# A change to a kernel

A Trainium2 kernel in raw Bass. Each change is traced through the code before it is run; then its result is given, and at the end why.

## The inputs

From the reference program:

~~~python
kernel_name = 'mk_dlrm_tower_d1_rec_r8_baf3f6'
~~~

The reference program's inputs, by name, type and shape:

~~~text
dense_ctx: float32 [512, 16]
ids: int32 [512, 39]
tbl_0: float32 [125000, 16]
tbl_1: float32 [1250, 16]
tbl_2: float32 [125000, 16]
tbl_3: float32 [125000, 16]
tbl_4: float32 [1000, 16]
tbl_5: float32 [1000, 16]
tbl_6: float32 [1000, 16]
tbl_7: float32 [12500, 16]
tbl_8: float32 [125000, 16]
tbl_9: float32 [125000, 16]
tbl_10: float32 [125000, 16]
tbl_11: float32 [1000, 16]
tbl_12: float32 [1250, 16]
tbl_13: float32 [12500, 16]
tbl_14: float32 [125000, 16]
tbl_15: float32 [125000, 16]
tbl_16: float32 [1000, 16]
tbl_17: float32 [1250, 16]
tbl_18: float32 [12500, 16]
tbl_19: float32 [1250, 16]
tbl_20: float32 [1250, 16]
tbl_21: float32 [1250, 16]
tbl_22: float32 [12500, 16]
tbl_23: float32 [125000, 16]
tbl_24: float32 [12500, 16]
tbl_25: float32 [12500, 16]
tbl_26: float32 [1000, 16]
tbl_27: float32 [1250, 16]
tbl_28: float32 [1000, 16]
tbl_29: float32 [12500, 16]
tbl_30: float32 [1000, 16]
tbl_31: float32 [1000, 16]
tbl_32: float32 [125000, 16]
tbl_33: float32 [125000, 16]
tbl_34: float32 [1000, 16]
tbl_35: float32 [1250, 16]
tbl_36: float32 [125000, 16]
tbl_37: float32 [12500, 16]
tbl_38: float32 [12500, 16]
W_top1: float32 [272, 512]
b_top1: float32 [512]
W_top2: float32 [512, 256]
b_top2: float32 [256]
W_top3: float32 [256, 1]
L0_rec_W0: float32 [128, 1521]
L0_rec_W1: float32 [128, 4992]
~~~

## The kernel

This version passes the check below. Parts that the changes do not touch are left out, as marked.

~~~python
from contextlib import ExitStack
import numpy as np
import concourse.bass as bass
from concourse import mybir
F32 = mybir.dt.float32
F32R = mybir.dt.float32r
I32 = mybir.dt.int32
ALU = mybir.AluOpType
ACT = mybir.ActivationFunctionType
P = 128
B, F, D, H = 512, 39, 16, 128
M1, M2, DENSE = 512, 256, 16
TILES = B // P
CB = 512 // D
COLS = P // CB
ALL = TILES * COLS
NG, GB = 4, 8
GF = F + 1
CHUNKS = 6
LEFT = F * (F + 1) // 2 - CHUNKS * P
STEPS = 4
SLOTS = COLS * STEPS
END = ALL * STEPS
SIZES = [125000, 1250, 125000, 125000, 1000, 1000, 1000, 12500, 125000, 125000, 125000, 1000, 1250, 12500,
         125000, 125000, 1000, 1250, 12500, 1250, 1250, 1250, 12500, 125000, 12500, 12500, 1000, 1250, 1000,
         12500, 1000, 1000, 125000, 125000, 1000, 1250, 125000, 12500, 12500]
ROWS_A, SPAN_A = 1000, 8
KEYS_A = ROWS_A // SPAN_A
NS = 8
NL = F - NS
WIDE = [NL + 1] + [NL] * (TILES - 1)
FIELDS_A = [f for f in range(F) if SIZES[f] == ROWS_A][0:NS]
ORDER = [f for f in range(F) if f not in FIELDS_A] + FIELDS_A
WA = SPAN_A * D
LOOKUPS = sum(WIDE)
PER_COL = WIDE[0] // COLS
LAST = STEPS - 1
E = B - P
LROWS = 96
LO = 64
ROWS = LO + F
SEL_ROWS = 112
BUFS = 3
DIRECT = BUFS
PER = P // WIDE[0]
MARKS = 2 + SPAN_A + 1
PIECES = [(t, f) for t in range(TILES) for f in range(WIDE[t] - NL, NS)]
G_START = [14, 14, 14, 12]
G_SPREAD = [(0, 2), (2, 3), (3, 5), (5, 6), (6, 8), (8, 10), (10, 11), (11, 13), (13, 14), (14, 16)]
G_DENSE = [(i, i + 2) for i in range(0, 16, 2)]
G_STEPS = [G_SPREAD, G_SPREAD, G_DENSE, G_DENSE[0:4]]
Z_STEPS = 5
LATE_COLS = 6
def base_fields():
    extra = list(range(LEFT, LEFT + P - 3 * F))
    return [p % 32 for p in range(96)] + [32 + (p % 7) for p in range(21)] + extra
def pair_tables():
    base = base_fields()
    want = [CHUNKS * base.count(v) + (v < LEFT) for v in range(F)]
    out = [{v} | {(v + s) % F for s in range(1, F // 2 + 1)} for v in range(F)]
    while True:
        over = [v for v in range(F) if len(out[v]) > want[v]]
        if not over:
            break
        came, queue = {over[0]: None}, [over[0]]
# ... lines 66 to 76 left out
    left = {v: sorted(out[v] - {v})[0] for v in range(LEFT)}
    rest = {v: sorted(out[v] - ({left[v]} if v in left else set())) for v in range(F)}
    partner = [[rest[base[p]].pop(0) for p in range(P)] for _ in range(CHUNKS)]
    return partner, left
def base_step(k):
    return STEPS * (k - 1) + (1 if k <= LATE_COLS else 0)
def split_step(k):
    return base_step(k) - (1 if k <= LATE_COLS else 2)
BASE_AT = {base_step(k): k for k in range(1, ALL)}
SPLIT_X_AT = {split_step(k): k for k in range(1, ALL)}
TURN_AT = {STEPS * (k + 1) + (1 if k + 2 <= LATE_COLS else 0): k for k in range(ALL)}
def t_uses():
    uses = [("base", 0)]
    for n in range(END + 1):
        if n in BASE_AT:
            uses.append(("base", BASE_AT[n]))
        if n in TURN_AT:
            uses.append(("xT", TURN_AT[n]))
    return uses
T_USES = t_uses()
def t_count(use):
    return T_USES.index(use) + 1
def lookups_of(k):
    t, c = divmod(k, COLS)
    first = sum(WIDE[0:t])
    return first + c * PER_COL, first + min((c + 1) * PER_COL, WIDE[t])
def rows_at(t):
    return sum(WIDE[0:t]) * P * D
SPLITS = {10: (0, 0, P), 26: (1, 0, P), 42: (2, 0, P), 54: (3, 0, P // 2), 58: (3, P // 2, P)}
HOT_AT = {2: 2, 6: 3}
def splits_done(t, p):
    return list(SPLITS.values()).index((t, p, P if t < TILES - 1 or p > 0 else P // 2)) + 1
def grams(n):
    for t in range(TILES):
        i = n - t * SLOTS - G_START[t]
        if 0 <= i < len(G_STEPS[t]):
            return [t * SLOTS + g for g in range(*G_STEPS[t][i])]
    return []
def layer2_at(n):
    for t in range(TILES - 1):
        i = n - t * SLOTS - G_START[t] - len(G_STEPS[t])
        if 0 <= i < Z_STEPS:
            return t, i * F // Z_STEPS, (i + 1) * F // Z_STEPS
    return None
def z_tile(n):
    for t in range(TILES - 1):
        if n == t * SLOTS + G_START[t] + len(G_STEPS[t]) + Z_STEPS:
            return t
    return None
def build(nc, small_ids, ids, keys, tables_a, marks, dense3, sel, ident, w0a, w0b, w1, wt1, wt1d3, wt2, wt3, b1,
          b2, tables, out):
    ctx = ExitStack()
    with ctx:
        def sb(name, shape, dt=F32):
            return ctx.enter_context(nc.sbuf_tensor(name, shape, dt))
        def ps(name, shape):
            return ctx.enter_context(nc.psum_tensor(name, shape, F32))
        def sem(name):
            return ctx.enter_context(nc.semaphore(name))
        rows_dram = nc.dram_tensor("rows_dram", (LOOKUPS, P, D), F32, kind="Internal")
        small_dram = nc.dram_tensor("small_dram", (B, NS, D), F32, kind="Internal")
        e_dram = nc.dram_tensor("e_dram", (B, D, 2 * GF), F32, kind="Internal")
        ids_sb = sb("ids_sb", [P, 2 * LOOKUPS], I32)
        index_sb = sb("index_sb", [P, LOOKUPS], I32)
        rows_sb = sb("rows_sb", [P, LOOKUPS, D])
        rows_hi = sb("rows_hi", [P, PER_COL, D], F32R)
        rows_lo = sb("rows_lo", [P, PER_COL, D], F32R)
        x_f = sb("x_f", [F, BUFS, 512])
        embT = sb("embT", [ROWS, 2, 512], F32R)
        emb_rows = sb("emb_rows", [P, WIDE[0] * D])
        emb_small = sb("emb_small", [P, TILES, NS * D])
        emb_split = sb("emb_split", [P, D, 2 * GF])
        sel_r = sb("sel_r", [SEL_ROWS, (CHUNKS + 2) * P], F32R)
# ... lines 150 to 157 left out
        x1_sb = sb("x1_sb", [P, 2, 512])
        x1T_hi = sb("x1T_hi", [P, COLS, NG, H], F32R)
        x1T_lo = sb("x1T_lo", [P, COLS, NG, H], F32R)
        e_diag = [sb(f"e_diag{i}", [P, GB, NG, 2 * GF], F32R) for i in range(COLS)]
        gram_sb = sb("gram_sb", [P, GF, P])
        z1T = sb("z1T", [P, B])
# ... lines 164 to 170 left out
        b2_sb = sb("b2_sb", [P, M2 // P])
        marks_sb = sb("marks_sb", [P, MARKS + NS])
        small_ids_sb = sb("small_ids_sb", [P, len(PIECES)], I32)
        place = sb("place", [P, len(PIECES)], I32)
# ... lines 175 to 183 left out
        prod_lo_flat = prod_lo[:, :, :, :].rearrange("p s a n -> p (s a n)")
        hot = [prod_lo_flat[0:KEYS_A, 0:NS * P], prod_lo_flat[0:KEYS_A, NS * P:2 * NS * P],
               x1T_hi_flat[0:KEYS_A, 2 * 512:], x1T_hi_flat[0:KEYS_A, 2 * 512:]]
        apart = x1T_lo_flat[0:KEYS_A, 2 * 512:]
        w0a_sb = prod[:, 0, :, :].rearrange("p a n -> p (a n)")[:, 0:(CHUNKS + 1) * H]
        w0b_sb = prod[:, 1, :, :].rearrange("p a n -> p (a n)")[:, 0:(CHUNKS + 1) * H]
# ... lines 190 to 194 left out
        def four_of_e(x):
            return x.rearrange("p s a n -> p (s a n)")[:, 0:4 * E].rearrange("p (k n) -> p k n", n=E)
# ... lines 197 to 205 left out
        sel_ps = [ps(f"sel_ps{i}", [P, 2, 512]) for i in range(2)]
        xt_pair = ps("xt_ps", [P, 2, 512])
        x1_ps, t_ps = xt_pair[:, 0, :], xt_pair[:, 1, :]
        gz_pair = ps("gz_ps", [P, 2, 512])
        gz_ps = [gz_pair[:, i, :] for i in range(2)]
        z_ps = gz_ps[1]
        h1_ps = [sel_ps[m // 2][:, m % 2, 0:E] for m in range(M1 // P)]
        h2_ps = [x1_ps[:, 0:E], sel_ps[0][:, 0, 0:E]]
        y_ps = sel_ps[0][0:1, 1, :]
        h1_late_ps, h2_late_ps = sel_ps[1][:, 0, :], sel_ps[1][:, 1, 0:M2]
        ids_in = sem("ids_in")
        index_ready = sem("index_ready")
        consts_in = sem("consts_in")
        dense_in = sem("dense_in")
        w1_in = sem("w1_in")
        tower_in = sem("tower_in")
        keys_in = sem("keys_in")
        small_a_in = sem("small_a_in")
        looked_up = [sem(f"looked_up{k}") for k in range(ALL)]
        small_stored = [sem(f"small_stored{t}") for t in range(TILES)]
        rows_stored = [sem(f"rows_stored{k}") for k in range(ALL)]
        x_in = [sem(f"x_in{i}") for i in range(BUFS)]
        x_small_in = [sem(f"x_small_in{i}") for i in range(BUFS)]
        rows_hi_done = sem("rows_hi_done")
        rows_lo_done = sem("rows_lo_done")
        x_hi_done = sem("x_hi_done")
        x_lo_done = sem("x_lo_done")
        emb_in = sem("emb_in")
        pick_ready = sem("pick_ready")
        keys_ready = sem("keys_ready")
        spread_done = sem("spread_done")
        hot_first_done = sem("hot_first_done")
        hot_done = sem("hot_done")
        apart_done = sem("apart_done")
        found_done = sem("found_done")
        picked_done = sem("picked_done")
        small_done = sem("small_done")
        sel_ready = sem("sel_ready")
        w0_sum = sem("w0_sum")
        w0_hi_done = sem("w0_hi_done")
        w0_ready = sem("w0_ready")
        diag_zero = sem("diag_zero")
        emb_hi_done = sem("emb_hi_done")
# ... lines 249 to 258 left out
        x1_taken = sem("x1_taken")
        diag_in = [sem(f"diag_in{i}") for i in range(COLS)]
        g_done = sem("g_done")
        g_taken = sem("g_taken")
# ... lines 263 to 282 left out
        block = ctx.enter_context(nc.Block())
        @block.sync
        def _(sp):
            def store_small(t):
                first = WIDE[t] - NL
                sp.wait_ge(small_done, t + 1)
                sp.dma_start(small_dram[t * P:(t + 1) * P, first:, :],
                             emb_small[:, t, first * D:].rearrange("p (f d) -> p f d", d=D)).then_inc(small_stored[t], 16)
            def store_rows(k):
                first, end = lookups_of(k)
                sp.wait_ge(looked_up[k], 16 * (end - first))
                sp.dma_start(rows_dram[first:end, :, :].rearrange("l p d -> p l d"), rows_sb[:, first:end, :]
                             ).then_inc(rows_stored[k], 16)
            def load_small(k):
                t, cols = k // COLS, slice(k * CB, (k + 1) * CB)
                if k >= BUFS:
                    sp.wait_ge(x_lo_done, k - BUFS + 1)
                sp.wait_ge(small_stored[t], 16)
                sp.dma_start(x_f[WIDE[t]:F, k % BUFS, :].rearrange("f (s d) -> f s d", d=D),
                             small_dram[cols, WIDE[t] - NL:, :].rearrange("s f d -> f s d")
                             ).then_inc(x_small_in[k % BUFS], 16)
            def load_x(k):
                t, c = divmod(k, COLS)
                n = WIDE[t]
                sp.wait_ge(rows_stored[k], 16)
                for f0, f1 in ((0, 16), (16, n)):
                    rows = bass.AP(rows_dram, rows_at(t) + (c * CB * n + f0) * D, [[D, f1 - f0], [n * D, CB], [1, D]])
                    sp.dma_start(x_f[f0:f1, k % BUFS, :].rearrange("f (s d) -> f s d", d=D), rows
                                 ).then_inc(x_in[k % BUFS], 16)
            def load_emb(t, p0, p1):
                n = WIDE[t]
                for k in range(t * COLS + p0 // CB, t * COLS + p1 // CB):
                    sp.wait_ge(rows_stored[k], 16)
                if t > 0:
                    sp.wait_ge(emb_lo_done, 2 * t)
                rows = bass.AP(rows_dram, rows_at(t) + p0 * n * D, [[n * D, p1 - p0], [1, n * D]])
                sp.dma_start(emb_rows[p0:p1, 0:n * D], rows).then_inc(emb_in, 16)
            def store_emb(t, p0, p1):
                sp.wait_ge(emb_lo_done, 2 * splits_done(t, p0))
                sp.dma_start(e_dram[t * P + p0:t * P + p1, :, :], emb_split[p0:p1, :, :]).then_inc(emb_stored, 16)
            def diagonals(t, c):
                sp.wait_ge(emb_stored, 16 * splits_done(t, c * CB // (P // 2) * (P // 2) if t == TILES - 1 else 0))
                if t == 0:
                    sp.wait_ge(diag_zero, c + 1)
                else:
                    sp.wait_ge(g_done, (t - 1) * SLOTS + NG * (c + 1))
                for k in range(GB):
                    rows = e_dram[t * P + c * CB:t * P + (c + 1) * CB, :, :].rearrange("(g k) d f -> k d g f", k=GB)
                    sp.dma_start(e_diag[c][k * D:(k + 1) * D, k, :, :].bitcast(F32), rows[k, :, :, :]
                                 ).then_inc(diag_in[c], 16)
            def bring(k):
                store_rows(k)
                load_small(k)
                load_x(k)
            def load_w1(i):
                sp.dma_start(w1_sb[:, i * 13:(i + 1) * 13, :], w1[:, i * 13:(i + 1) * 13, :]).then_inc(w1_in, 16)
            sp.dma_start(ids_sb[:, :], ids).then_inc(ids_in, 16)
            sp.dma_start(keys_sb, keys).then_inc(keys_in, 16)
            sp.dma_start(marks_sb[:, :], marks).then_inc(keys_in, 16)
            sp.dma_start(small_a, tables_a).then_inc(small_a_in, 16)
            sp.dma_start(small_ids_sb[:, :], small_ids).then_inc(keys_in, 16)
            sp.dma_start(w0a_sb, w0a).then_inc(consts_in, 16)
            sp.dma_start(w0b_sb, w0b).then_inc(consts_in, 16)
            sp.dma_start(sel_sb, sel).then_inc(consts_in, 16)
            sp.dma_start(ident_sb[:, :], ident).then_inc(consts_in, 16)
            store_small(0)
            load_small(0)
            store_small(1)
            store_rows(0)
            load_small(1)
            sp.dma_start(dense3_sb, dense3).then_inc(dense_in, 16)
            sp.dma_start(wt1d3_sb, wt1d3).then_inc(dense_in, 16)
            load_small(2)
            load_w1(0)
            store_rows(1)
# ... lines 358 to 368 left out
            store_small(3)
            for t in range(TILES - 1):
                k = COLS * (t + 1)
                if t > 0:
                    bring(k)
# ... lines 374 to 378 left out
                bring(k + 1)
                if t == TILES - 2:
                    load_emb(t + 1, 0, P // 2)
                diagonals(t, 2)
                diagonals(t, 3)
                bring(k + 2)
                bring(k + 3)
                if t == TILES - 2:
                    store_emb(t + 1, 0, P // 2)
                    diagonals(t + 1, 0)
                load_emb(t + 1, P // 2 if t == TILES - 2 else 0, P)
            diagonals(TILES - 1, 1)
            store_emb(TILES - 1, P // 2, P)
            diagonals(TILES - 1, 2)
            diagonals(TILES - 1, 3)
            sp.wait_ge(y_done, 1)
            sp.dma_start(out, y_sb).then_inc(y_out, 16)
            sp.wait_ge(y_out, 16)
        @block.gpsimd
        def _(pool):
            pool.wait_ge(index_ready, 1)
            for k in range(ALL):
                for i in range(*lookups_of(k)):
                    pool.indirect_dma_start(
                        rows_sb[:, i, :], None, tables,
                        bass.IndirectOffsetOnAxis(ap=index_sb[:, i:i + 1], axis=0),
                    ).then_inc(looked_up[k], 16)
        @block.tensor
        def _(pe):
            def selector(c):
                return sel_r[0:ROWS, c * P:(c + 1) * P]
            def t_turn(use):
                if use != T_USES[0]:
                    pe.wait_ge(t_free, t_count(use) - 1)
            def base_rows(k):
                t_turn(("base", k))
                if k == 0:
                    pe.wait_ge(sel_ready, 1)
                pe.wait_ge(x_lo_done, k + 1)
                nc.tensor.matmul(t_ps, selector(0), embT[:, k % 2, :], start=True, stop=True).then_inc(t_full, 1)
            def transpose_x1(k):
                t_turn(("xT", k))
                pe.wait_ge(x1_taken, k + 1)
                for g in range(NG):
                    mm = nc.tensor.transpose(t_ps[:, g * P:(g + 1) * P], x1_sb[:, k % 2, g * P:(g + 1) * P],
                                             ident_sb[:, :])
                mm.then_inc(t_full, 1)
            def partners(n):
                k, s = divmod(n, STEPS)
                if n >= 2:
                    pe.wait_ge(mult_done, n - 1)
                if s < LAST:
                    for a in range(2):
                        mm = nc.tensor.matmul(sel_ps[s % 2][:, a, :], selector(1 + 2 * s + a), embT[:, k % 2, :],
                                              start=True, stop=True)
                else:
                    mm = nc.tensor.matmul(sel_ps[s % 2][0:LROWS, 0, :], selector(1 + CHUNKS)[:, 0:LROWS],
                                          embT[:, k % 2, :], start=True, stop=True)
                mm.then_inc(sel_done, 1)
            def main(n):
                k, s = divmod(n, STEPS)
                if n == 0:
                    pe.wait_ge(w0_ready, 1)
# ... lines 442 to 469 left out
            def layer2(t, j0, j1):
                if j0 == 0:
                    pe.wait_ge(g_taken, (t + 1) * SLOTS)
                    if t == 0:
                        pe.wait_ge(w1_in, 3 * 16)
                for j in range(j0, j1):
                    mm = nc.tensor.matmul(z_ps[:, 0:P], w1_sb[:, j, :], gram_sb[:, j, :],
                                          start=(j == 0), stop=(j == F - 1))
                if j1 == F:
                    mm.then_inc(z_done, 1)
# ... lines 480 to 493 left out
            def tower2(m):
                if m == 0:
                    pe.wait_ge(wt_ready, 2)
                    pe.wait_ge(x1_taken, ALL)
                cols = slice(m * P, (m + 1) * P)
                for k in range(M1 // P):
                    pe.wait_ge(h1_lo_done, k + 1)
                    nc.tensor.matmul(h2_ps[m], wt2_hi[:, k, cols], h1_hi[:, k, :], start=(k == 0), stop=False)
                    nc.tensor.matmul(h2_ps[m], wt2_hi[:, k, cols], h1_lo[:, k, :], start=False, stop=False)
                    mm = nc.tensor.matmul(h2_ps[m], wt2_lo[:, k, cols], h1_hi[:, k, :], start=False,
                                          stop=(k == M1 // P - 1))
                mm.then_inc(h2_ps_done, 1)
            def eighth(pair, f):
                return pair[:, f // 4, f % 4 * P:(f % 4 + 1) * P]
            def spread(t, pair):
                if t == 0:
                    pe.wait_ge(pick_ready, 1)
                    pe.wait_ge(keys_ready, 3)
                elif t > 1:
                    pe.wait_ge(picked_done, t if t == 3 else 1)
                for f in range(WIDE[t] - NL, NS):
                    row = pick_r[:, f:f + 1].to_broadcast([NS, KEYS_A])
                    mm = nc.tensor.matmul(eighth(pair, f)[0:KEYS_A, :], row, keys_r[:, t * P:(t + 1) * P],
                                          start=True, stop=True)
                mm.then_inc(spread_done, 1)
            def find(t, pair):
                if t == 0:
                    pe.wait_ge(hot_first_done, 1)
                    pe.wait_ge(small_a_in, 16)
                else:
                    pe.wait_ge(hot_done, t)
                for f in range(WIDE[t] - NL, NS):
                    mm = nc.tensor.matmul(eighth(pair, f), hot[t][:, f * P:(f + 1) * P].bitcast(F32),
                                          small_a[0:KEYS_A, f * WA:(f + 1) * WA], start=True, stop=True)
                mm.then_inc(found_done, 1)
            def keep_busy(times, n):
                for _ in range(times):
                    nc.tensor.matmul(sel_ps[1][:, 0, 0:n], small_a[0:KEYS_A, 0:P], small_a[0:KEYS_A, 0:n],
                                     start=True, stop=True)
            spread(0, sel_ps[0])
# ... lines 534 to 541 left out
            for n in range(END):
                k, s = divmod(n, STEPS)
                if n in BASE_AT:
                    base_rows(BASE_AT[n])
# ... lines 546 to 565 left out
            for i in range(60, 64):
                gram(i)
                if i % 2 == 1:
                    tower1(i // 2 - 28)
            layer2(TILES - 1, 0, F)
            pe.wait_ge(tower_in, 5 * 16)
            tower2(0)
            pe.wait_ge(z_taken, 2 * TILES)
            for m in range(M1 // P):
                o = h1_late_ps[:, m * P:(m + 1) * P]
# ... lines 576 to 582 left out
                for k in range(M1 // P):
                    pe.wait_ge(h1_late_done, k + 1)
                    mm = nc.tensor.matmul(h2_late_ps[:, m * P:(m + 1) * P], wt2_sb[:, k, m * P:(m + 1) * P],
                                          h1_late[:, k, :], start=(k == 0), stop=(k == M1 // P - 1))
            mm.then_inc(h2_late_ps_done, 1)
            for k in range(M2 // P):
                pe.wait_ge(h2_done, k + 1)
                nc.tensor.matmul(y_ps[:, 0:E], wt3_sb[:, k:k + 1], h2[:, k, :],
                                 start=(k == 0), stop=(k == M2 // P - 1))
            for k in range(M2 // P):
                pe.wait_ge(h2_late_done, k + 1)
                mm = nc.tensor.matmul(y_ps[:, E:B], wt3_sb[:, k:k + 1], h2_late[:, k, :],
                                      start=(k == 0), stop=(k == M2 // P - 1))
            mm.then_inc(y_ps_done, 1)
        @block.scalar
        def _(act):
            def copy(o, i):
                return nc.scalar.activation(o, i, ACT.Copy)
            def split_x(k):
                if k >= 2:
                    act.wait_ge(sel_done, STEPS * (k - 1))
                if k < DIRECT:
                    act.wait_ge(looked_up[k], 16 * PER_COL)
                    if k > 0:
                        act.wait_ge(rows_lo_done, k)
                    copy(rows_hi[:, :, :], rows_sb[:, k * PER_COL:(k + 1) * PER_COL, :]).then_inc(rows_hi_done, 1)
                    act.wait_ge(rows_hi_done, k + 1)
                    to = embT[0:WIDE[0], k % 2, :].rearrange("f (l j d) -> f l j d", j=PER, d=D)
                    for j in range(PER):
                        copy(to[:, :, j, :], rows_hi[j * WIDE[0]:(j + 1) * WIDE[0], :, :].bitcast(F32))
                    act.wait_ge(x_small_in[k % BUFS], 16 * (k // BUFS + 1))
                    copy(embT[WIDE[0]:F, k % 2, :], x_f[WIDE[0]:F, k % BUFS, :]).then_inc(x_hi_done, 1)
                else:
                    act.wait_ge(x_small_in[k % BUFS], 16 * (k // BUFS + 1))
                    act.wait_ge(x_in[k % BUFS], 2 * 16 * (k // BUFS))
                    copy(embT[0:F, k % 2, :], x_f[:, k % BUFS, :]).then_inc(x_hi_done, 1)
            def split_emb(t, p0, p1):
                n, rows = WIDE[t], slice(p0, p1)
                act.wait_ge(emb_in, 16 * splits_done(t, p0))
                if t > 0:
                    act.wait_ge(emb_stored, 16 * t)
                copy(emb_split[rows, :, 0:n].bitcast(F32R), emb_rows[rows, 0:n * D].rearrange("p (f d) -> p d f", d=D)
                     ).then_inc(emb_hi_done, 1)
                act.wait_ge(small_done, t + 1)
                copy(emb_split[rows, :, n:F].bitcast(F32R),
                     emb_small[rows, t, (n - NL) * D:].rearrange("p (f d) -> p d f", d=D)).then_inc(emb_hi_done, 1)
            def take_base(k):
                act.wait_ge(t_full, t_count(("base", k)))
                if k >= 2:
                    act.wait_ge(mult_done, STEPS * (k - 1))
                copy(base_sb[:, k % 2, :], t_ps).then_inc(t_free, 1)
            def take_x1T(k):
                act.wait_ge(t_full, t_count(("xT", k)))
                copy(x1T_hi[:, k % COLS, :, :].rearrange("p n h -> p (n h)"), t_ps).then_inc(xT_hi_done, 1)
            def products_hi(n):
                s = n % STEPS
                act.wait_ge(mult_done, n + 1)
                if n >= STEPS:
                    act.wait_ge(main_done, n - STEPS + 1)
                if s < LAST:
                    copy(prod_hi[:, s, :, :], prod[:, s, :, :]).then_inc(hi_done, 1)
                else:
                    copy(prod_hi[0:LROWS, s, 0, :], prod[0:LROWS, s, 0, :]).then_inc(hi_done, 1)
            def take_x1(k):
                act.wait_ge(main_done, STEPS * (k + 1))
                copy(x1_sb[:, k % 2, :], x1_ps).then_inc(x1_taken, 1)
            def take_gram(i):
                act.wait_ge(g_done, i + 1)
                if i % SLOTS == 0 and i > 0:
                    act.wait_ge(z_taken, 2 * (i // SLOTS))
                b0 = i % SLOTS * GB
                copy(gram_sb[:, :, b0:b0 + GB].rearrange("p j b -> p b j"),
                     gz_ps[i % 2][:, 0:GB * GF].rearrange("p (b j) -> p b j", b=GB)).then_inc(g_taken, 1)
            def dense_high():
                act.wait_ge(dense_in, 2 * 16)
                copy(dense3_r[:, :], dense3_sb)
                copy(wt1d3_r[:, :], wt1d3_sb).then_inc(dense_hi_done, 1)
            def relu(o, i, bias):
                return nc.scalar.activation(o, i, ACT.Relu, bias=bias)
            def z_high():
                act.wait_ge(z_taken, 2 * (TILES - 1))
                copy(z_hi[:, 0, :], z1T[:, 0:E])
                copy(z_hi[:, 1, :], z2T[:, 0:E]).then_inc(z_hi_done, 1)
            def weights_high(i):
                if i == 0:
                    act.wait_ge(tower_in, 5 * 16)
                act.wait_ge(main_done, END - 3 + i)
                copy([wt1_hi, wt2_hi][i], [wt1_sb, wt2_sb][i][:, :, :]).then_inc(wt_hi_done, 1)
            def take_h1(m):
                if m == 0:
                    act.wait_ge(main_done, END)
                    act.wait_ge(lo_done, END)
                act.wait_ge(h1_ps_done, m + 1)
                relu(h1[:, m, :], h1_ps[m], b1_sb[:, m:m + 1])
                relu(h1_hi[:, m, :], h1_ps[m], b1_sb[:, m:m + 1]).then_inc(h1_hi_done, 1)
            def zero_diag(i):
                nc.scalar.activation(e_diag[i][:, :, :, :].rearrange("p b g f -> p (b g f)"),
                                     marks_sb[:, 2:3].to_broadcast([P, NG * GB * 2 * GF]), ACT.Copy,
                                     scale=0.0).then_inc(diag_zero, 1)
            def hot_act(t, pair):
                act.wait_ge(spread_done, t + 1)
                if t > 1:
                    act.wait_ge(found_done, t)
                found = pair[0:KEYS_A, :, :].rearrange("k a n -> k (a n)")
                nc.scalar.activation(apart, found, ACT.Abs, bias=marks_sb[0:KEYS_A, 0:1]).then_inc(apart_done, 1)
                act.wait_ge(apart_done, t)
                nc.scalar.activation(hot[t], apart.bitcast(F32), ACT.Relu, scale=-1.0,
                                     bias=marks_sb[0:KEYS_A, MARKS - 1:MARKS]).then_inc(hot_done, 1)
            act.wait_ge(keys_in, 3 * 16)
            copy(pick_r, marks_sb[0:NS, MARKS:]).then_inc(pick_ready, 1)
            nc.scalar.activation(embT[32:LO, :, :], marks_sb[32:LO, 2:3].unsqueeze(2).to_broadcast([LO - 32, 2, 512]),
                                 ACT.Copy, scale=0.0)
            hot_act(1, sel_ps[1])
            act.wait_ge(consts_in, 4 * 16)
            copy(sel_r[:, :], sel_sb).then_inc(sel_ready, 1)
            act.wait_ge(w0_sum, 1)
            copy(w0_hi[:, :, :].rearrange("p k h -> p (k h)"), w0a_sb).then_inc(w0_hi_done, 1)
            split_x(0)
            take_base(0)
            products_hi(0)
            for n in range(END):
                k, s = divmod(n, STEPS)
                if n + 1 < END:
                    products_hi(n + 1)
                if n in SPLIT_X_AT:
                    split_x(SPLIT_X_AT[n])
                if n > 0:
                    for i in grams(n - 1):
# ... lines 711 to 737 left out
            take_h1(2)
            take_h1(3)
            weights_high(1)
            def take_h2(m):
                act.wait_ge(h2_ps_done, m + 1)
                relu(h2[:, m, :], h2_ps[m], b2_sb[:, m:m + 1]).then_inc(h2_done, 1)
            take_h2(0)
            act.wait_ge(h1_late_ps_done, 1)
            for m in range(M1 // P):
                relu(h1_late[:, m, :], h1_late_ps[:, m * P:(m + 1) * P], b1_sb[:, m:m + 1]).then_inc(h1_late_done, 1)
            take_h2(1)
            act.wait_ge(h2_late_ps_done, 1)
            for m in range(M2 // P):
                relu(h2_late[:, m, :], h2_late_ps[:, m * P:(m + 1) * P], b2_sb[:, m:m + 1]).then_inc(h2_late_done, 1)
            act.wait_ge(y_ps_done, 1)
            copy(y_sb, y_ps).then_inc(y_done, 1)
        @block.vector
        def _(dve):
            def subtract(o, whole, hi):
                return nc.vector.tensor_tensor(o, whole, hi, ALU.subtract)
            def split_x(k):
                if k < DIRECT:
                    dve.wait_ge(rows_hi_done, k + 1)
                    subtract(rows_lo[:, :, :], rows_sb[:, k * PER_COL:(k + 1) * PER_COL, :], rows_hi[:, :, :].bitcast(F32)
                             ).then_inc(rows_lo_done, 1)
                    dve.wait_ge(rows_lo_done, k + 1)
                    to = embT[LO:LO + WIDE[0], k % 2, :].rearrange("f (l j d) -> f l j d", j=PER, d=D)
                    for j in range(PER):
                        nc.vector.tensor_copy(to[:, :, j, :], rows_lo[j * WIDE[0]:(j + 1) * WIDE[0], :, :].bitcast(F32))
                    dve.wait_ge(x_hi_done, k + 1)
                    subtract(embT[LO + WIDE[0]:ROWS, k % 2, :], x_f[WIDE[0]:F, k % BUFS, :], embT[WIDE[0]:F, k % 2, :].bitcast(F32)
                             ).then_inc(x_lo_done, 1)
                else:
                    dve.wait_ge(x_hi_done, k + 1)
                    subtract(embT[LO:ROWS, k % 2, :], x_f[:, k % BUFS, :], embT[0:F, k % 2, :].bitcast(F32)
                             ).then_inc(x_lo_done, 1)
            def split_emb(t, p0, p1):
                n, rows, done = WIDE[t], slice(p0, p1), 2 * splits_done(t, p0)
                dve.wait_ge(emb_hi_done, done - 1)
                subtract(emb_split[rows, :, GF:GF + n], emb_rows[rows, 0:n * D].rearrange("p (f d) -> p d f", d=D),
                         emb_split[rows, :, 0:n]).then_inc(emb_lo_done, 1)
                dve.wait_ge(emb_hi_done, done)
                subtract(emb_split[rows, :, GF + n:GF + F],
                         emb_small[rows, t, (n - NL) * D:].rearrange("p (f d) -> p d f", d=D),
                         emb_split[rows, :, n:F]).then_inc(emb_lo_done, 1)
            def multiply(n):
                k, s = divmod(n, STEPS)
                dve.wait_ge(sel_done, n + 1)
                if s == 0:
                    dve.wait_ge(t_free, t_count(("base", k)))
                if n >= STEPS:
                    dve.wait_ge(hi_done, n - STEPS + 1)
                if s < LAST:
                    base = base_sb[:, k % 2, :].unsqueeze(1).to_broadcast([P, 2, 512])
                    nc.vector.tensor_tensor(prod[:, s, :, :], sel_ps[s % 2][:, :, :], base,
                                            ALU.mult).then_inc(mult_done, 1)
                else:
                    nc.vector.tensor_tensor(prod[0:LROWS, s, 0, :], sel_ps[s % 2][0:LROWS, 0, :],
                                            base_sb[0:LROWS, k % 2, :], ALU.mult).then_inc(mult_done, 1)
            def products_lo(n):
                s = n % STEPS
                dve.wait_ge(hi_done, n + 1)
                if n >= STEPS:
                    dve.wait_ge(main_done, n - STEPS + 1)
                if s < LAST:
                    subtract(prod_lo[:, s, :, :], prod[:, s, :, :],
                             prod_hi[:, s, :, :].bitcast(F32)).then_inc(lo_done, 1)
                else:
                    subtract(prod_hi[32:64, s, 0, :], prod[32:64, s, 0, :],
                             prod_hi[32:64, s, 0, :].bitcast(F32)).then_inc(lo_done, 1)
            def take_x1T(k):
                dve.wait_ge(xT_hi_done, k + 1)
                subtract(x1T_lo[:, k % COLS, :, :].rearrange("p n h -> p (n h)"), t_ps,
                         x1T_hi[:, k % COLS, :, :].rearrange("p n h -> p (n h)").bitcast(F32)).then_inc(t_free, 1)
            def take_z(t):
                dve.wait_ge(g_taken, (t + 1) * SLOTS)
                done = slice(t * P, (t + 1) * P)
                nc.vector.tensor_copy(z1T[:, done], gram_sb[:, F, :]).then_inc(z_taken, 1)
                dve.wait_ge(z_done, t + 1)
                nc.vector.tensor_copy(z2T[:, done], z_ps[:, 0:P]).then_inc(z_taken, 1)
            def dense_low():
                dve.wait_ge(dense_hi_done, 1)
                subtract(dense3_r[32:64, :], dense3_sb[32:64, :], dense3_r[32:64, :].bitcast(F32))
                subtract(wt1d3_r[64:96, :], wt1d3_sb[64:96, :],
                         wt1d3_r[64:96, :].bitcast(F32)).then_inc(dense_ready, 1)
            def z_low():
                dve.wait_ge(z_hi_done, 1)
                subtract(z_lo[:, 0, :], z1T[:, 0:E], z_hi[:, 0, :].bitcast(F32))
                subtract(z_lo[:, 1, :], z2T[:, 0:E], z_hi[:, 1, :].bitcast(F32)).then_inc(z_ready, 1)
            def weights_low(i):
                dve.wait_ge(wt_hi_done, i + 1)
                subtract([wt1_lo, wt2_lo][i], [wt1_sb, wt2_sb][i][:, :, :],
                         [wt1_hi, wt2_hi][i].bitcast(F32)).then_inc(wt_ready, 1)
            def h1_low(m):
                dve.wait_ge(h1_hi_done, m + 1)
                subtract(h1_lo[:, m, :], h1[:, m, :], h1_hi[:, m, :].bitcast(F32)).then_inc(h1_lo_done, 1)
            def index():
                dve.wait_ge(ids_in, 16)
                nc.vector.tensor_tensor(index_sb[:, :], ids_sb[:, 0:LOOKUPS], ids_sb[:, LOOKUPS:],
                                        ALU.add).then_inc(index_ready, 1)
            def keys_and_masks():
                dve.wait_ge(keys_in, 3 * 16)
                nc.vector.tensor_scalar(keys_sb, keys_sb, -SPAN_A, None, ALU.bitwise_and).then_inc(keys_ready, 1)
                nc.vector.tensor_scalar(place[:, :], small_ids_sb[:, :], SPAN_A - 1, None, ALU.bitwise_and
                                        ).then_inc(keys_ready, 1)
                dve.wait_ge(keys_ready, 2)
                nc.vector.tensor_copy(keys_r, keys_sb).then_inc(keys_ready, 1)
                a = place[:, :].unsqueeze(2).to_broadcast([P, len(PIECES), SPAN_A])
                b = marks_sb[:, 2:2 + SPAN_A].unsqueeze(1).to_broadcast([P, len(PIECES), SPAN_A])
                nc.vector.tensor_tensor(mask_sb, a, b, ALU.is_equal).then_inc(keys_ready, 1)
            def hot_first(pair):
                first = (WIDE[0] - NL) * P
                dve.wait_ge(spread_done, 1)
                nc.vector.tensor_scalar(hot[0][:, first:], pair[0:KEYS_A, :, :].rearrange("k a n -> k (a n)")[:, first:],
                                        marks_sb[0:KEYS_A, 1:2], None, ALU.is_equal).then_inc(hot_first_done, 1)
            def pick(t, pair):
                dve.wait_ge(found_done, t + 1)
                dve.wait_ge(keys_ready, 4)
                if t > 0:
                    dve.wait_ge(small_done, t)
                first, end = WIDE[t] - NL, NS
                m, n = PIECES.index((t, first)), end - first
                found = pair[:, :, :].rearrange("p a n -> p (a n)")[:, first * WA:]
                keep = picked[:, 0:n * WA]
                masks = mask_sb[:, m:m + n, :].unsqueeze(2).to_broadcast([P, n, D, SPAN_A])
                nc.vector.tensor_tensor(keep.rearrange("p (f d a) -> p f d a", d=D, a=SPAN_A),
                                        found.rearrange("p (f d a) -> p f d a", d=D, a=SPAN_A), masks, ALU.mult
                                        ).then_inc(picked_done, 1)
                dve.wait_ge(picked_done, t + 1)
                nc.vector.tensor_reduce(emb_small[:, t, first * D:], keep.rearrange("p (f a) -> p f a", a=SPAN_A),
                                        mybir.AxisListType.X, ALU.add).then_inc(small_done, 1)
            index()
            keys_and_masks()
            hot_first(sel_ps[0])
            pick(0, gz_pair)
            dve.wait_ge(consts_in, 4 * 16)
            nc.vector.tensor_tensor(w0a_sb, w0a_sb, w0b_sb, ALU.add).then_inc(w0_sum, 1)
            pick(1, sel_ps[0])
            split_x(0)
            dve.wait_ge(w0_hi_done, 1)
            n = CHUNKS * H
            subtract(w0_lo[:, :, :].rearrange("p k h -> p (k h)"), w0a_sb[:, 0:n],
                     w0_hi[:, 0:CHUNKS, :].rearrange("p k h -> p (k h)").bitcast(F32))
            subtract(w0_hi[64:96, CHUNKS, :], w0a_sb[64:96, n:n + H],
                     w0_hi[64:96, CHUNKS, :].bitcast(F32)).then_inc(w0_ready, 1)
            dve.wait_ge(w0_ready, 1)
            multiply(0)
            multiply(1)
# ... lines 886 to 916 left out
def kernel(**inputs):
# ... lines 918 to 922 left out
    rows = np.arange(P)
# ... lines 924 to 945 left out
    first = np.cumsum([0] + [SIZES[f] for f in ORDER[0:WIDE[0] - 1]]).astype(ids.dtype)
    at, plus, small_ids = [], [], []
    for t, n in enumerate(WIDE):
        rows = ids[t * P:(t + 1) * P]
        at.append(rows[:, 0:n].reshape(n, P).T)
        plus.append(np.tile(first[0:n], (P, 1)).reshape(n, P).T)
# ... lines 952 to 981 left out
    aps = {n: nc.dram_tensor(f"{n}_dram", a.shape, mybir.dt.from_np(a.dtype), kind="ExternalInput").ap()
           for n, a in arrays.items()}
    out = nc.dram_tensor("y_dram", (1, B), F32, kind="ExternalOutput").ap()
# ... lines 985 to 988 left out
~~~

## The check

Each version is built for the chip and then run in the instruction-level simulator with its race detector on. The run must end, and the outputs must be finite and agree with the reference within bounds. A version can fail by a data race, a semaphore race, a deadlock, NaN or inf, wrong values, a read of memory that it has not written, or a refusal by the build. The simulator fills memory that was never written with NaN and refuses most reads of bytes that still belong to an earlier tile.

## Change 1, to the kernel above

~~~diff
--- before.py
+++ after.py
@@ -28,7 +28,7 @@
 KEYS_A = ROWS_A // SPAN_A
 NS = 8
 NL = F - NS
-WIDE = [NL + 1] + [NL] * (TILES - 1)
+WIDE = [NL + 1] * TILES
 FIELDS_A = [f for f in range(F) if SIZES[f] == ROWS_A][0:NS]
 ORDER = [f for f in range(F) if f not in FIELDS_A] + FIELDS_A
 WA = SPAN_A * D
@@ -41,7 +41,6 @@
 ROWS = LO + F
 SEL_ROWS = 112
 BUFS = 3
-DIRECT = BUFS
 PER = P // WIDE[0]
 MARKS = 2 + SPAN_A + 1
 PIECES = [(t, f) for t in range(TILES) for f in range(WIDE[t] - NL, NS)]
@@ -224,7 +223,6 @@
         looked_up = [sem(f"looked_up{k}") for k in range(ALL)]
         small_stored = [sem(f"small_stored{t}") for t in range(TILES)]
         rows_stored = [sem(f"rows_stored{k}") for k in range(ALL)]
-        x_in = [sem(f"x_in{i}") for i in range(BUFS)]
         x_small_in = [sem(f"x_small_in{i}") for i in range(BUFS)]
         rows_hi_done = sem("rows_hi_done")
         rows_lo_done = sem("rows_lo_done")
@@ -301,14 +299,6 @@
                 sp.dma_start(x_f[WIDE[t]:F, k % BUFS, :].rearrange("f (s d) -> f s d", d=D),
                              small_dram[cols, WIDE[t] - NL:, :].rearrange("s f d -> f s d")
                              ).then_inc(x_small_in[k % BUFS], 16)
-            def load_x(k):
-                t, c = divmod(k, COLS)
-                n = WIDE[t]
-                sp.wait_ge(rows_stored[k], 16)
-                for f0, f1 in ((0, 16), (16, n)):
-                    rows = bass.AP(rows_dram, rows_at(t) + (c * CB * n + f0) * D, [[D, f1 - f0], [n * D, CB], [1, D]])
-                    sp.dma_start(x_f[f0:f1, k % BUFS, :].rearrange("f (s d) -> f s d", d=D), rows
-                                 ).then_inc(x_in[k % BUFS], 16)
             def load_emb(t, p0, p1):
                 n = WIDE[t]
                 for k in range(t * COLS + p0 // CB, t * COLS + p1 // CB):
@@ -333,7 +323,6 @@
             def bring(k):
                 store_rows(k)
                 load_small(k)
-                load_x(k)
             def load_w1(i):
                 sp.dma_start(w1_sb[:, i * 13:(i + 1) * 13, :], w1[:, i * 13:(i + 1) * 13, :]).then_inc(w1_in, 16)
             sp.dma_start(ids_sb[:, :], ids).then_inc(ids_in, 16)
@@ -601,21 +590,16 @@
             def split_x(k):
                 if k >= 2:
                     act.wait_ge(sel_done, STEPS * (k - 1))
-                if k < DIRECT:
-                    act.wait_ge(looked_up[k], 16 * PER_COL)
-                    if k > 0:
-                        act.wait_ge(rows_lo_done, k)
-                    copy(rows_hi[:, :, :], rows_sb[:, k * PER_COL:(k + 1) * PER_COL, :]).then_inc(rows_hi_done, 1)
-                    act.wait_ge(rows_hi_done, k + 1)
-                    to = embT[0:WIDE[0], k % 2, :].rearrange("f (l j d) -> f l j d", j=PER, d=D)
-                    for j in range(PER):
-                        copy(to[:, :, j, :], rows_hi[j * WIDE[0]:(j + 1) * WIDE[0], :, :].bitcast(F32))
-                    act.wait_ge(x_small_in[k % BUFS], 16 * (k // BUFS + 1))
-                    copy(embT[WIDE[0]:F, k % 2, :], x_f[WIDE[0]:F, k % BUFS, :]).then_inc(x_hi_done, 1)
-                else:
-                    act.wait_ge(x_small_in[k % BUFS], 16 * (k // BUFS + 1))
-                    act.wait_ge(x_in[k % BUFS], 2 * 16 * (k // BUFS))
-                    copy(embT[0:F, k % 2, :], x_f[:, k % BUFS, :]).then_inc(x_hi_done, 1)
+                act.wait_ge(looked_up[k], 16 * PER_COL)
+                if k > 0:
+                    act.wait_ge(rows_lo_done, k)
+                copy(rows_hi[:, :, :], rows_sb[:, k * PER_COL:(k + 1) * PER_COL, :]).then_inc(rows_hi_done, 1)
+                act.wait_ge(rows_hi_done, k + 1)
+                to = embT[0:WIDE[0], k % 2, :].rearrange("f (l j d) -> f l j d", j=PER, d=D)
+                for j in range(PER):
+                    copy(to[:, :, j, :], rows_hi[j * WIDE[0]:(j + 1) * WIDE[0], :, :].bitcast(F32))
+                act.wait_ge(x_small_in[k % BUFS], 16 * (k // BUFS + 1))
+                copy(embT[WIDE[0]:F, k % 2, :], x_f[WIDE[0]:F, k % BUFS, :]).then_inc(x_hi_done, 1)
             def split_emb(t, p0, p1):
                 n, rows = WIDE[t], slice(p0, p1)
                 act.wait_ge(emb_in, 16 * splits_done(t, p0))
@@ -756,21 +740,16 @@
             def subtract(o, whole, hi):
                 return nc.vector.tensor_tensor(o, whole, hi, ALU.subtract)
             def split_x(k):
-                if k < DIRECT:
-                    dve.wait_ge(rows_hi_done, k + 1)
-                    subtract(rows_lo[:, :, :], rows_sb[:, k * PER_COL:(k + 1) * PER_COL, :], rows_hi[:, :, :].bitcast(F32)
-                             ).then_inc(rows_lo_done, 1)
-                    dve.wait_ge(rows_lo_done, k + 1)
-                    to = embT[LO:LO + WIDE[0], k % 2, :].rearrange("f (l j d) -> f l j d", j=PER, d=D)
-                    for j in range(PER):
-                        nc.vector.tensor_copy(to[:, :, j, :], rows_lo[j * WIDE[0]:(j + 1) * WIDE[0], :, :].bitcast(F32))
-                    dve.wait_ge(x_hi_done, k + 1)
-                    subtract(embT[LO + WIDE[0]:ROWS, k % 2, :], x_f[WIDE[0]:F, k % BUFS, :], embT[WIDE[0]:F, k % 2, :].bitcast(F32)
-                             ).then_inc(x_lo_done, 1)
-                else:
-                    dve.wait_ge(x_hi_done, k + 1)
-                    subtract(embT[LO:ROWS, k % 2, :], x_f[:, k % BUFS, :], embT[0:F, k % 2, :].bitcast(F32)
-                             ).then_inc(x_lo_done, 1)
+                dve.wait_ge(rows_hi_done, k + 1)
+                subtract(rows_lo[:, :, :], rows_sb[:, k * PER_COL:(k + 1) * PER_COL, :], rows_hi[:, :, :].bitcast(F32)
+                         ).then_inc(rows_lo_done, 1)
+                dve.wait_ge(rows_lo_done, k + 1)
+                to = embT[LO:LO + WIDE[0], k % 2, :].rearrange("f (l j d) -> f l j d", j=PER, d=D)
+                for j in range(PER):
+                    nc.vector.tensor_copy(to[:, :, j, :], rows_lo[j * WIDE[0]:(j + 1) * WIDE[0], :, :].bitcast(F32))
+                dve.wait_ge(x_hi_done, k + 1)
+                subtract(embT[LO + WIDE[0]:ROWS, k % 2, :], x_f[WIDE[0]:F, k % BUFS, :], embT[WIDE[0]:F, k % 2, :].bitcast(F32)
+                         ).then_inc(x_lo_done, 1)
             def split_emb(t, p0, p1):
                 n, rows, done = WIDE[t], slice(p0, p1), 2 * splits_done(t, p0)
                 dve.wait_ge(emb_hi_done, done - 1)
~~~

### Trace

1. The hunks, in order.
 - `WIDE = [NL + 1] * TILES`: NL = 39-8 = 31, so WIDE goes from [32,31,31,31] to [32,32,32,32]. It touches LOOKUPS (125 to 128), `ids_sb`, `index_sb`, `rows_sb`, `rows_dram`, PIECES (31 to 28), `lookups_of`, `rows_at`, and each loop from `WIDE[t] - NL`.
 - `DIRECT` goes.
 - The semaphores `x_in` go.
 - `load_x` goes, with its `rows_stored` wait and its two DMAs into `x_f`.
 - `bring` loses its `load_x(k)`.
 - Scalar `split_x`: every k takes the path through `rows_hi`.
 - Vector `split_x`: every k takes the path through `rows_lo`.

2. Do the lookups of a late column match the direct layout? COLS = 4, PER_COL = 8, PER = 4. For k = 3: t = 0, c = 3, lookups 24..31. For k = 7: first = 32, so 56..63. For k = 15: 96+24 = 120..127. `rows_sb[:, k * PER_COL:(k + 1) * PER_COL, :]` gives the same ranges, and `looked_up[k]` reaches 16*8 = 128. The host lays ids out with `rows[:, 0:n].reshape(n, P).T`; at n = 32, lookup l, partition p is sample 4l + p//32, field p%32. The copies from `rows_hi[j * WIDE[0]:(j + 1) * WIDE[0], ...]` therefore place sample 4l+j at field p%32. With 31 fields this would not hold; with 32 in every tile it does. Closed.

3. Are `rows_hi` and `rows_lo`, single buffers, safe for 16 columns? At k = 7 the Scalar engine runs `act.wait_ge(rows_lo_done, k)` before rewriting `rows_hi`, so the Vector subtract of k = 6 has read it. Its own copies of k = 6 are covered too: Vector waits for their `x_hi_done` 7 before it issues multiply(23), and Scalar waits for that one's `mult_done` 24 in `products_hi(23)` before split_x(7). At k = 15 the values are 15 and 16. Both semaphores have one incrementer each. Closed, if the unprinted Vector call sites hold.

4. Can Vector write `embT[64:96, k % 2]` while PE still reads column k-2? Scalar waits `sel_done >= 4(k-1)` before the copy that raises `rows_hi_done`, and Vector waits for `rows_hi_done >= k+1`. For k = 7 that is sel_done 24, all partners of column 5. The order carries through.

5. Does the new wait on `rows_lo_done` make a cycle? split_x(7) is at n = 22, split_x(6) at n = 20. From other engines Vector's split_x(6) needs only `rows_hi_done` 7 and `x_hi_done` 7, both raised by Scalar in its earlier split_x(6). `looked_up` comes from GpSimd, which waits only for `index_ready`. Vector's call sites are left out, but none of the printed waits points forward to split_x(7).

6. The removed `load_x`: which waits went with it? `x_in` was awaited only in the deleted branch. Now only `x_f[32:39]` is read, and `load_small` writes `x_f[WIDE[t]:F]`, the same seven rows from `small_dram[..., 1:, :]`. `load_emb` still waits for `rows_stored` itself. `load_small(k)` waits `x_lo_done >= k-2`, which follows both reads of the slot. Whether the left-out sync lines call `load_x` cannot be seen.

7. Space: `rows_sb` grows by 3*64 = 192 bytes per partition, `ids_sb` by 24, `index_sb` by 12; the two PIECES index tiles shrink by 12 each. The total cannot be formed from the printed lines, and the growth is small.

8. The new field 31 in tiles 1..3: `split_emb` uses n = 32, `emb_rows` has 32*16 columns, `emb_split` columns 32..38 come from `emb_small[..., D:]`. `pick` takes first = 1, `PIECES.index((t, 1))` exists, and `found[:, first * WA:]` skips eighth 0. These agree.

9. `spread` now runs `for f in range(WIDE[t] - NL, NS)` from 1 for tiles 1..3 too. The eighths written are 1..7. Eighth 0, `pair[:, 0, 0:128]`, was written at f = 0 before and is now skipped. Who reads it?
 - `hot_first` for tile 0 slices `[:, first:]`, so it avoids it.
 - `hot_act` does not: `found = pair[0:KEYS_A, :, :].rearrange("k a n -> k (a n)")` and `nc.scalar.activation(apart, found, ACT.Abs, ...)` read all 1024 columns of 125 partitions.

10. Does something else fill eighth 0 first? For t = 1 the pair is `sel_ps[1]` (`hot_act(1, sel_ps[1])`). `keep_busy` writes `sel_ps[1][:, 0, 0:n]`, but its call is in left-out lines, so t = 1 alone stays open. For t = 2, `spread` waits `picked_done` 1, which is the pick of tile 0 from `gz_pair`; for t = 3 it waits 3. That points to `gz_pair` for both, although the calls are left out. `find(0)` writes that pair only from f = 1, and `find(2)` also from 1. The grams that fill `gz_ps[0]` begin at n = 14 (`G_START`), while HOT_AT puts the hot steps at n = 2 and 6. `keep_busy` never touches `gz_pair`. So `gz_pair[0:125, 0, 0:128]` has no printed writer before `hot_act(2)`.

11. Does it reach the result? NaN there goes through `apart` into `hot[t][:, 0:128]`, but `find` takes `hot[t][:, f * P:(f + 1) * P]` for f >= 1 and `pick` skips eighth 0. The outputs would stay finite. The fault is the read itself: 125 x 128 fp32 words of PSUM that the kernel has not written, which the check counts as a failure. The Trainium skill's PSUM page says that data in PSUM persists from whatever ran before, so nothing in the chip defines these words.

12. Weighing: the direct path for all columns, its counts and its buffer reuse hold. The fault is the unsliced operand in `hot_act` after `spread` stopped writing eighth 0, met at tile 1 if no `keep_busy` came first, otherwise at tile 2. It does not depend on timing. The forecast is a read of unwritten PSUM; NaN reported on the way is the nearest alternative wording of the same fault.

Verdict before the run: it reads memory that it has not written, or goes out of bounds (chance of passing: 12 in 100).

### Result

The version read memory that it had not written, or went out of bounds.

~~~text
RuntimeError: Attempt to read data for psum tensor sel_ps1 (id: 2) accessed memory that's partially uninitialized
~~~

## Trying a fix

Steps 9 and 10 found this fault. The message's `sel_ps1` is the pair of `hot_act(1, sel_ps[1])`, the tile that step 10 left open. A repair must start the operands of `hot_act` at column `(WIDE[t] - NL) * P` = 128, as `hot_first` does, for all three tiles.

~~~diff
--- before.py
+++ after.py
@@ -668,8 +668,9 @@
                 if t > 1:
                     act.wait_ge(found_done, t)
-                found = pair[0:KEYS_A, :, :].rearrange("k a n -> k (a n)")
-                nc.scalar.activation(apart, found, ACT.Abs, bias=marks_sb[0:KEYS_A, 0:1]).then_inc(apart_done, 1)
+                first = (WIDE[t] - NL) * P
+                found = pair[0:KEYS_A, :, :].rearrange("k a n -> k (a n)")[:, first:]
+                nc.scalar.activation(apart[:, first:], found, ACT.Abs, bias=marks_sb[0:KEYS_A, 0:1]).then_inc(apart_done, 1)
                 act.wait_ge(apart_done, t)
-                nc.scalar.activation(hot[t], apart.bitcast(F32), ACT.Relu, scale=-1.0,
+                nc.scalar.activation(hot[t][:, first:], apart[:, first:].bitcast(F32), ACT.Relu, scale=-1.0,
                                      bias=marks_sb[0:KEYS_A, MARKS - 1:MARKS]).then_inc(hot_done, 1)
             act.wait_ge(keys_in, 3 * 16)
~~~

`spread` writes eighths 1 to 7, and both activations now cover exactly those 896 columns. `find` takes `hot[t]` from f = 1 only, so the skipped 128 columns have no printed reader. No count or allocation changes. The remaining risk is a second fault hidden behind the first, in the column path for late columns, in the left-out host layout or in a left-out call; the printed counts hold, so a pass is likely. Chance of passing: 85 in 100.

The patched version passed the check.

The run passed, so the unwritten read is gone and the check found no second fault behind it. That the calls for tiles 2 and 3, which stand in left-out lines, needed the slice was not tested alone. The patch cures the fault: both activations skip the 128 unwritten columns, and the change stays whole, with no overlap given up. The slice is one repair and not the only one, so "must" above is too strong: `spread` could instead keep writing eighth 0 for tiles 1 to 3 (not run). The patched version was not run on a chip.

## Why change 1 failed

The rule comes from the check: a read like this activation's, of memory that was never written, fails, even when the values read are thrown away later. In the passing kernel the same lines were protected because `WIDE[1]` was 31, so the loop in `spread` began at 0 and filled all eight eighths.

On a chip only the checker's objection falls away. The PSUM page of the Trainium skill says that PSUM keeps earlier data, so stale words would be read into `hot[t][:, 0:128]`. `find` begins at f = 1 and `pick` skips eighth 0, so nothing printed uses them (not run).

The trace in hindsight. The forecast was right, by the true cause. Step 9 decided it, and it holds.

Step 10 left tile 1 open because the `keep_busy` call stands in left-out lines. The result settles that: at the failing read `sel_ps1` was not fully written, so nothing had fully covered eighth 0. Step 10's placing of tiles 2 and 3 in `gz_pair` rests on the `picked_done` waits and on left-out calls, and the failing run stopped without showing it.

Steps 3 and 5 rest partly on unprinted Vector call sites. The patched version keeps the all-column `split_x` path and passes, so neither the race nor the cycle that they ruled out appeared there.

To carry over. When a constant shortens the loop that fills a buffer, compare the new written range with every reader of that buffer, including readers the diff leaves alone and whose extra columns are thrown away later.
